# A change to a kernel

A Trainium2 kernel in raw Bass. Each change is traced through the code before it is run; then its result is given, and at the end why.

## The inputs

From the reference program:

~~~python
kernel_name = 'mk_xattn_ffn_d1_seqx_r8_78fb73'
~~~

The reference program's inputs, by name, type and shape:

~~~text
x: float32 [4, 256, 256]
itok_BxS_13_99985: int32 [4, 256]
ctx_2048: float32 [4, 256, 256]
L0_ffn_gate_w: float32 [1024, 256]
L0_ffn_gate_b: float32 [1024]
L0_ffn_val_w: float32 [1024, 256]
L0_ffn_val_b: float32 [1024]
L0_ffn_out_w: float32 [256, 1024]
L0_ffn_out_b: float32 [256]
~~~

## The kernel

This version passes the check below. Parts that the changes do not touch are left out, as marked.

~~~python
from contextlib import ExitStack
import numpy as np
import concourse.bass as bass
from concourse import mybir
ALU = mybir.AluOpType
ACT = mybir.ActivationFunctionType
AXIS_X = mybir.AxisListType.X
F32 = mybir.dt.float32
F32R = mybir.dt.float32r
BF16 = mybir.dt.bfloat16
I32 = mybir.dt.int32
P = 128
TOKENS, D = 1024, 256
E, F = 4, 256
HIDDEN = 4 * D
VOCAB = 12500
PER_EXPERT = VOCAB // E
TILES = TOKENS // P
GROUPS = 2
GT = TILES // GROUPS
GN = GT * P
KD = D // P
KH = HIDDEN // P
FB = F // P
UNITS = GROUPS * E * FB
GU = E * FB
RING = 4
AHEAD = 3
BC = 2 * HIDDEN // P
QCOLS = D + P
CH = HIDDEN // 512
EPS = 1e-5
CLIP = 1e-5
QMAX = 127.0
ROUND = 12582912.0
def unit(n):
    return n // GU, n % GU // FB, n % FB
def build(nc, x, ids, ctx_t, gate_t, val_t, out_t, gate_b, val_b, out_b, eye, out):
    with ExitStack() as stack:
        def sb(name, shape, dt):
            return stack.enter_context(nc.sbuf_tensor(name, shape, dt))
        def sem(name):
            return stack.enter_context(nc.semaphore(name))
        x_sb = sb("x_sb", [P, TILES, D], F32)
        ids_sb = sb("ids_sb", [P, TOKENS], I32)
        ident = sb("ident", [P, P], F32)
# ... lines 47 to 55 left out
        mean_var = sb("mean_var", [P, TILES, 2], F32)
        var_eps = sb("var_eps", [P, TILES], F32)
        rstd = sb("rstd", [P, TILES], F32)
        shift = sb("shift", [P, TILES], F32)
        shift2 = sb("shift2", [P, TILES], F32)
        h = sb("h", [P, TILES, D], F32)
        ht_hi = sb("ht_hi", [P, KD, TOKENS], F32R)
        ht_lo = sb("ht_lo", [P, KD, TOKENS], F32R)
# ... lines 64 to 81 left out
        out_b_sb = sb("out_b_sb", [P, D], F32)
        x1 = sb("x1", [P, TILES, D], F32)
        x1b = sb("x1b", [P, TILES, D], F32)
        stats2 = sb("stats2", [P, TILES, 6], F32)
        mean_var2 = sb("mean_var2", [P, TILES, 2], F32)
        var_eps2 = sb("var_eps2", [P, TILES], F32)
        rstd2 = sb("rstd2", [P, TILES], F32)
        h2 = h
        h2_max = sb("h2_max", [P, TILES], F32)
# ... lines 91 to 95 left out
        q_ext = sb("q_ext", [P, TILES, QCOLS], BF16)
        qt = sb("qt", [P, TILES, KD + 1, P], BF16)
        gate_act = sb("gate_act", [P, 2, HIDDEN], F32)
        hid = sb("hid", [P, 2, HIDDEN], F32)
# ... lines 100 to 105 left out
        result = sb("result", [P, TILES, D], F32)
        bank = [stack.enter_context(nc.psum_tensor(f"bank{i}", [P, 512], F32)) for i in range(8)]
        y_ps = [bank[j // 2][:, j % 2 * D:(j % 2 + 1) * D] for j in range(GT)]
        p_ps = [bank[2 + i][:, :] for i in range(RING)]
        gv_ps = [bank[2 + i][:, :] for i in range(4)]
        hidt_ps = [bank[i][:, :].bitcast(BF16).rearrange("p (k t) -> p k t", k=KH) for i in range(2)]
        ht_ps = [bank[6][:, :], bank[7][:, :]]
        qt_ps = [bank[6 + i][:, 0:QCOLS].bitcast(BF16).rearrange("p (j c) -> p j c", j=2) for i in range(2)]
        o_ps = [bank[6][:, 0:D], bank[7][:, 0:D]]
        gamma_ps = [bank[7][:, i:i + 1] for i in range(3)]
        x_in = [sem(f"x_in{i}") for i in range(3)]
        ids_in = sem("ids_in")
        eye_in = sem("eye_in")
        ctx_in = [sem(f"ctx_in{e}") for e in range(E)]
        w_in = [sem(f"w_in{i}") for i in range(3)]
        bias_in = sem("bias_in")
        out_b_in = sem("out_b_in")
        consts = sem("consts")
# ... lines 124 to 126 left out
        mask_made = sem("mask_made")
        shift_made = sem("shift_made")
        shift2_made = sem("shift2_made")
        deq_out_made = sem("deq_out_made")
        ln_chain = sem("ln_chain")
        var_ready = sem("var_ready")
        rstd_made = sem("rstd_made")
        h_made = sem("h_made")
        ht_done = sem("ht_done")
        ht_hi_made = sem("ht_hi_made")
        ht_lo_made = sem("ht_lo_made")
        ctx_hi_made = sem("ctx_hi_made")
        ctx_lo_made = [sem(f"ctx_lo_made{e}") for e in range(E)]
# ... lines 140 to 147 left out
        w_total = sem("w_total")
        gamma_chain = sem("gamma_chain")
        gamma_made = sem("gamma_made")
        above_made = sem("above_made")
# ... lines 152 to 155 left out
        x1_made = sem("x1_made")
        x1b_made = sem("x1b_made")
        var2_ready = sem("var2_ready")
        rstd2_made = sem("rstd2_made")
# ... lines 160 to 167 left out
        qt_made = sem("qt_made")
# ... lines 169 to 178 left out
        scaled_made = sem("scaled_made")
# ... lines 180 to 184 left out
        def in_group(g):
            return slice(g * GT, (g + 1) * GT)
        def flat(ap):
            return ap.rearrange("p a b -> p (a b)")
        block = stack.enter_context(nc.Block())
        @block.sync
        def _(sp):
            sp.dma_start(x_sb[:, 0:2, :], x_v[:, 0:2, :]).then_inc(x_in[0], 16)
            sp.dma_start(x_sb[:, 2:4, :], x_v[:, 2:4, :]).then_inc(x_in[1], 16)
            sp.dma_start(ident[:, :], eye).then_inc(eye_in, 16)
            sp.dma_start(ctx_sb[:, 0, :, :], ctx_t[:, 0, :, :]).then_inc(ctx_in[0], 16)
            sp.dma_start(ids_sb[:, :], ids.partition_broadcast(P)).then_inc(ids_in, 16)
            sp.dma_start(x_sb[:, in_group(1), :], x_v[:, in_group(1), :]).then_inc(x_in[2], 16)
            for e in range(1, E):
                sp.dma_start(ctx_sb[:, e, :, :], ctx_t[:, e, :, :]).then_inc(ctx_in[e], 16)
            for i, w in enumerate((gate_t, val_t, out_t)):
                sp.dma_start(w_sb[:, i, :], w).then_inc(w_in[i], 16)
            sp.dma_start(bias_sb[0:P // 2, :], gate_b).then_inc(bias_in, 16)
            sp.dma_start(bias_sb[P // 2:P, :], val_b).then_inc(bias_in, 16)
            sp.dma_start(out_b_sb[:, :], out_b.partition_broadcast(P)).then_inc(out_b_in, 16)
            sp.wait_ge(bias_parts, 3)
            sp.wait_ge(consts, 3)
            for row, part in enumerate((0, 1, 2, 0, 1, 0)):
                sp.dma_start(bias_rows[row:row + 1, :], bias_part[:, part, :]).then_inc(bias_placed, 16)
            for j in range(TILES):
                if j < TILES - 1:
                    sp.wait_ge(result_made, j + 1)
                else:
                    sp.wait_ge(last_result_made, 1)
                sp.dma_start(out_v[:, j, :], result[:, j, :]).then_inc(stored, 16)
            sp.wait_ge(stored, 16 * TILES)
        @block.gpsimd
        def _(pool):
            pool.memset(minus_half[:, :], -0.5).then_inc(consts, 1)
            pool.memset(ones[:, :], 1.0).then_inc(consts, 1)
            pool.memset(bias_rows[:, :], 0.0).then_inc(consts, 1)
            def make_rstd(first, count, variance, result, ready, need, made):
                pool.wait_ge(ready, need)
                tiles = slice(first, first + count)
                pool.tensor_tensor(result[:, tiles], variance[:, tiles], minus_half[:, 0:count],
                                   ALU.pow).then_inc(made, 1)
            def make_x1b(j):
                pool.wait_ge(out_b_in, 16)
                pool.wait_ge(x1_made, j // 2 + 1)
                pool.tensor_tensor(x1b[:, j, :], x1[:, j, :], out_b_sb[:, :], ALU.add).then_inc(x1b_made, 1)
            def rest_ctx(e):
                pool.wait_ge(ctx_hi_made, e + 1)
                pool.tensor_tensor(ctx_lo[:, e, :, :], ctx_sb[:, e, :, :], ctx_hi[:, e, :, :].bitcast(F32),
                                   ALU.subtract).then_inc(ctx_lo_made[e], 1)
            def add_result(j):
                pool.wait_ge(scaled_made, j + 1)
                pool.wait_ge(x1b_made, j + 1)
                pool.tensor_tensor(result[:, j, :], result[:, j, :], x1b[:, j, :], ALU.add).then_inc(result_made, 1)
            def round_h2(j):
                pool.wait_ge(scale_x_made, j // GT + 1)
                pool.wait_ge(h2_made, j + 1)
                pool.tensor_scalar(h2[:, j, :], h2[:, j, :], scale_x[:, j:j + 1], ROUND,
                                   ALU.mult, ALU.add).then_inc(h2_rounded, 1)
            def make_q(j):
                pool.wait_ge(h2_rounded, j + 1)
                pool.wait_ge(consts, 4)
                pool.tensor_scalar(q_ext[:, j, 0:D], h2[:, j, :], -ROUND, 1.0,
                                   ALU.add, ALU.mult).then_inc(q_made, 1)
            pool.wait_ge(consts, 1)
            make_rstd(0, 2, var_eps, rstd, var_ready, 1, rstd_made)
            make_rstd(2, 2, var_eps, rstd, var_ready, 2, rstd_made)
            pool.memset(q_ext[:, :, D:QCOLS], 0.0).then_inc(consts, 1)
            pool.wait_ge(ge_made, 1)
            pool.tensor_scalar(mask[:, 0, :], ge[:, 0, :], -1.0, 1.0, ALU.mult, ALU.add).then_inc(mask0_made, 1)
            rest_ctx(1)
            make_rstd(GT, GT, var_eps, rstd, var_ready, 3, rstd_made)
            for n in range(UNITS):
                g, e, fb = unit(n)
# ... lines 258 to 262 left out
                else:
                    pool.wait_ge(ge_made, E - 1)
                tokens = slice(g * GN, (g + 1) * GN)
                chosen = mask[:, e, tokens] if e < E - 1 else ge[:, E - 2, tokens]
                pool.tensor_tensor(gu[:, n % RING, :], gu[:, n % RING, :], chosen,
                                   ALU.mult).then_inc(silu_masked_made, 1)
                if n in (0, 2):
                    rest_ctx(n // 2 + 2)
                if n == 11:
                    make_rstd(0, GT, var_eps2, rstd2, var2_ready, 1, rstd2_made)
                if n in (12, 13):
                    make_x1b(2 * (n - 12))
                    make_x1b(2 * (n - 12) + 1)
            for j in range(GT):
                round_h2(j)
                make_q(j)
            make_rstd(GT, GT, var_eps2, rstd2, var2_ready, 2, rstd2_made)
            for j in range(TILES):
                pool.wait_ge(scale_h_made, j + 1)
# ... lines 282 to 288 left out
                if j == 1:
                    for t in range(GT, TILES):
                        round_h2(t)
                        make_q(t)
                if j in (2, 3, 4, 5):
                    make_x1b(j + 2)
                if j >= 3:
                    add_result(j - 3)
# ... lines 297 to 299 left out
        def _(act):
            nc.scalar.preload_act_table(ACT.Silu)
            def split_ctx(e):
                act.wait_ge(ctx_in[e], 16)
                act.activation(ctx_hi[:, e, :, :], ctx_sb[:, e, :, :], ACT.Copy).then_inc(ctx_hi_made, 1)
            def split_ht(g, k):
                act.wait_ge(ht_done, KD * g + k + 1)
                act.activation(ht_hi[:, k, g * GN:(g + 1) * GN], ht_ps[k], ACT.Copy).then_inc(ht_hi_made, 1)
            def sum_weights(i, c):
                act.wait_ge(w_in[i], 16)
                if i + c:
                    act.wait_ge(abs_summed, 2 * i + c)
                act.activation(w_abs[:, :], w_sb[:, i, c * 1024:(c + 1) * 1024], ACT.Abs,
                               accum_out=w_sum[:, i, c:c + 1]).then_inc(abs_summed, 1)
            def norm(j, source, rs, sh, target, made):
                act.activation(target[:, j, :], source[:, j, :], ACT.Identity, scale=rs[:, j:j + 1],
                               bias=sh[:, j:j + 1]).then_inc(made, 1)
            def copy_qt(g, b):
                act.wait_ge(qt_done, 2 * g + b + 1)
                j = g * GT + 2 * b
                act.activation(qt[:, j:j + 2, :, :].rearrange("p j k t -> p (j k t)"),
                               flat(qt_ps[b]), ACT.Copy).then_inc(qt_made, 1)
            split_ctx(0)
            split_ctx(1)
            split_ht(0, 0)
            split_ht(0, 1)
            for n in range(UNITS + 1):
                if n < UNITS:
                    act.wait_ge(p_done, n + 1)
                    if n >= RING:
                        act.wait_ge(gu_lo_made, n - RING + 1)
                    act.activation(gu[:, n % RING, :], p_ps[n % RING], ACT.Silu).then_inc(silu_made, 1)
                if n >= 1:
                    m = n - 1
                    act.wait_ge(gu_made, m + 1)
                    if m >= RING:
                        act.wait_ge(y_done, m - RING + 1)
                    act.activation(gu_hi[:, m % RING, :], gu[:, m % RING, :], ACT.Copy).then_inc(gu_hi_made, 1)
                if n == 0:
                    split_ctx(2)
                    split_ctx(3)
                if n in (1, 2):
                    act.wait_ge(shift_made, 1)
                    for j in range(GT + 2 * (n - 1), GT + 2 * n):
                        norm(j, x_sb, rstd, shift, h, h_made)
                if n == 3:
                    sum_weights(0, 0)
                    sum_weights(0, 1)
                if n == 5:
                    sum_weights(1, 0)
                if n == 4:
                    split_ht(1, 0)
                    split_ht(1, 1)
                if n == 6:
                    sum_weights(1, 1)
                if n in (8, 9):
                    sum_weights(2, n - 8)
                if n in (12, 13):
                    act.wait_ge(shift2_made, 1)
                    for j in range(2 * (n - 12), 2 * (n - 11)):
                        norm(j, x1, rstd2, shift2, h2, h2_made)
            copy_qt(0, 0)
            copy_qt(0, 1)
            def scale_output(j):
                act.wait_ge(o_done, j + 1)
                act.wait_ge(deq_out_made, j + 1)
                act.activation(result[:, j, :], o_ps[j % 2], ACT.Copy,
                               scale=deq_out[:, j:j + 1]).then_inc(scaled_made, 1)
            for j in range(TILES + 2):
                for c in range(CH):
                    if j < TILES:
                        act.wait_ge(gv_done, CH * j + c + 1)
                        act.wait_ge(deq_made, j // GT + 1)
                        if j >= 2:
                            act.wait_ge(hid_made, CH * (j - 2) + c + 1)
                        act.activation(gate_act[:, j % 2, c * 512:(c + 1) * 512], gv_ps[2 * c], ACT.Silu,
                                       scale=deq[:, j, 0:1]).then_inc(gate_made, 1)
                    if c == 0 and j >= 2:
                        m = j - 2
                        act.wait_ge(hidt_done, m + 1)
                        if m >= 2:
                            act.wait_ge(o_done, m - 1)
                        act.activation(hid_t[:, m % 2, :, :], hidt_ps[m % 2], ACT.Copy).then_inc(hidt_made, 1)
                        if j == 2:
                            copy_qt(1, 0)
                            copy_qt(1, 1)
                        if j >= 3:
                            scale_output(j - 3)
                if j == 0:
                    act.wait_ge(shift2_made, 2)
                    for t in range(GT, TILES):
                        norm(t, x1, rstd2, shift2, h2, h2_made)
        @block.vector
        def _(dve):
            count = {"ln": 0}
            def stats_of(tiles, source, st, ready=None):
                for j in tiles:
                    if ready is not None:
                        dve.wait_ge(ready, j // 2 + 1)
                    dve.bn_stats(st[:, j, :], source[:, j, :]).then_inc(ln_chain, 1)
                    count["ln"] += 1
            def variance_of(tiles, st, mv, ve, ready):
                before = count["ln"]
                for i, j in enumerate(tiles):
                    dve.wait_ge(ln_chain, before - len(tiles) + i + 1)
                    dve.bn_aggr(mv[:, j, :], st[:, j, :]).then_inc(ln_chain, 1)
                count["ln"] += len(tiles)
                dve.wait_ge(ln_chain, count["ln"])
                tiles = slice(tiles[0], tiles[-1] + 1)
                dve.tensor_scalar(ve[:, tiles], mv[:, tiles, 1], EPS, None, ALU.add).then_inc(ready, 1)
            def shift_of(g, mv, rs, sh, ready, need, made):
                dve.wait_ge(ready, need)
                tiles = in_group(g)
                dve.scalar_tensor_tensor(sh[:, tiles], mv[:, tiles, 0], -1.0, rs[:, tiles],
                                         ALU.mult, ALU.mult).then_inc(made, 1)
            def rest_ht(g, k):
                tokens = slice(g * GN, (g + 1) * GN)
                dve.wait_ge(ht_hi_made, KD * g + k + 1)
                dve.tensor_tensor(ht_lo[:, k, tokens], ht_ps[k], ht_hi[:, k, tokens].bitcast(F32),
                                  ALU.subtract).then_inc(ht_lo_made, 1)
            def rest_ctx(e):
                dve.wait_ge(ctx_hi_made, e + 1)
                dve.tensor_tensor(flat(ctx_lo[:, e, :, :]), flat(ctx_sb[:, e, :, :]),
                                  flat(ctx_hi[:, e, :, :]).bitcast(F32), ALU.subtract).then_inc(ctx_lo_made[e], 1)
            def make_ge(i):
                dve.wait_ge(ids_in, 16)
                dve.tensor_scalar(ge[:, i, :], ids_sb[:, :], float((i + 1) * PER_EXPERT), None,
                                  ALU.is_ge).then_inc(ge_made, 1)
            def make_mask(e):
                dve.wait_ge(ge_made, e + 1)
                dve.tensor_tensor(mask[:, e, :], ge[:, e - 1, :], ge[:, e, :], ALU.subtract).then_inc(mask_made, 1)
            def make_gamma(i):
                dve.wait_ge(w_total, i + 1)
                dve.tensor_scalar(gamma[:, i:i + 1], gamma_ps[i], 1.0 / (HIDDEN * D), CLIP, ALU.mult,
                                  ALU.max).then_inc(gamma_chain, 1)
                dve.wait_ge(gamma_chain, i + 1)
                dve.tensor_scalar(half[:, i:i + 1], gamma[:, i:i + 1], 0.5, None, ALU.mult).then_inc(gamma_made, 1)
                dve.tensor_scalar(neg_half[:, i:i + 1], gamma[:, i:i + 1], -0.5, None, ALU.mult).then_inc(gamma_made, 1)
                dve.reciprocal(inv_gamma[:, i:i + 1], gamma[:, i:i + 1]).then_inc(gamma_made, 1)
            def find_above(i, c):
                dve.wait_ge(gamma_made, 3 * (i + 1))
                if i:
                    dve.wait_ge(w_q_made, 4 * i)
                part = slice(c * 1024, (c + 1) * 1024)
                dve.tensor_scalar(above[:, part], w_sb[:, i, part], half[:, i:i + 1], None,
                                  ALU.is_gt).then_inc(above_made, 1)
            def quantise(i, c):
                part = slice(c * 512, (c + 1) * 512)
                dve.wait_ge(above_made, 2 * i + c // 2 + 1)
                dve.scalar_tensor_tensor(w_q[:, i, part], w_sb[:, i, part], neg_half[:, i:i + 1], above[:, part],
                                         ALU.is_lt, ALU.subtract).then_inc(w_q_made, 1)
            def split_bias():
                dve.wait_ge(bias_in, 32)
                dve.wait_ge(gamma_made, 6)
                for i in range(2):
                    rows = slice(i * P // 2, (i + 1) * P // 2)
                    dve.tensor_scalar(bias_n[rows, :], bias_sb[rows, :], inv_gamma[rows, i:i + 1], -1.0,
                                      ALU.mult, ALU.mult).then_inc(bias_chain, 1)
                dve.wait_ge(bias_chain, 2)
                dve.tensor_copy(bias_part[:, 0, :], bias_n[:, :]).then_inc(bias_parts, 1)
                dve.wait_ge(bias_parts, 1)
                dve.tensor_tensor(bias_r[:, :], bias_n[:, :], bias_part[:, 0, :], ALU.subtract).then_inc(bias_chain, 1)
                dve.wait_ge(bias_chain, 3)
                dve.tensor_copy(bias_part[:, 1, :], bias_r[:, :]).then_inc(bias_parts, 1)
                dve.wait_ge(bias_parts, 2)
                dve.tensor_tensor(bias_r2[:, :], bias_r[:, :], bias_part[:, 1, :], ALU.subtract).then_inc(bias_chain, 1)
                dve.wait_ge(bias_chain, 4)
                dve.tensor_copy(bias_part[:, 2, :], bias_r2[:, :]).then_inc(bias_parts, 1)
            def add_y(g):
                dve.wait_ge(y_done, GU * (g + 1))
                for b in range(2):
                    tiles = slice(g * GT + 2 * b, g * GT + 2 * b + 2)
                    dve.tensor_tensor(flat(x1[:, tiles, :]), flat(x_sb[:, tiles, :]), bank[b][:, :],
                                      ALU.add).then_inc(x1_made, 1)
            def find_max(g, half_of):
                tiles = slice(g * GT + 2 * half_of, g * GT + 2 * half_of + 2)
                dve.wait_ge(h2_made, tiles.stop)
                dve.tensor_reduce(h2_max[:, tiles], h2[:, tiles, :], AXIS_X, ALU.max,
                                  apply_absolute_value=True).then_inc(scale_chain, 1)
            def scales_x(g):
                tiles = in_group(g)
                c = 7 * g + 2
                dve.wait_ge(scale_chain, c)
                dve.tensor_scalar(step_x[:, tiles], h2_max[:, tiles], CLIP, 1.0 / QMAX, ALU.max,
                                  ALU.mult).then_inc(scale_chain, 1)
                dve.wait_ge(scale_chain, c + 1)
                dve.reciprocal(scale_x[:, tiles], step_x[:, tiles]).then_inc(scale_x_made, 1)
                dve.wait_ge(consts, 4)
                dve.wait_ge(scale_x_made, g + 1)
                def spread(ap, n):
                    return ap[:, tiles].unsqueeze(2).to_broadcast([P, GT, n])
                dve.tensor_copy(q_ext[:, tiles, D:D + 3], spread(scale_x, 3)).then_inc(scale_chain, 1)
                dve.wait_ge(scale_chain, c + 2)
                dve.tensor_tensor(scale_r[:, tiles], scale_x[:, tiles], q_ext[:, tiles, D], ALU.subtract).then_inc(scale_chain, 1)
                dve.wait_ge(scale_chain, c + 3)
                dve.tensor_copy(q_ext[:, tiles, D + 3:D + 5], spread(scale_r, 2)).then_inc(scale_chain, 1)
                dve.wait_ge(scale_chain, c + 4)
                dve.tensor_tensor(scale_r2[:, tiles], scale_r[:, tiles], q_ext[:, tiles, D + 3], ALU.subtract).then_inc(scale_chain, 1)
                dve.wait_ge(scale_chain, c + 5)
                dve.tensor_copy(q_ext[:, tiles, D + 5], scale_r2[:, tiles]).then_inc(coef_made, 1)
                for i in range(2):
                    ins = dve.tensor_scalar(deq[:, tiles, i], step_x[:, tiles], gamma[:, i:i + 1], -1.0, ALU.mult, ALU.mult)
                ins.then_inc(deq_made, 1)
            def gu_unit(n):
                dve.wait_ge(silu_masked_made, n + 1)
                dve.tensor_tensor(gu[:, n % RING, :], gu[:, n % RING, :], p_ps[n % RING], ALU.mult).then_inc(gu_made, 1)
            def lo_unit(n):
                dve.wait_ge(gu_hi_made, n + 1)
                if n >= RING:
                    dve.wait_ge(y_done, n - RING + 1)
                dve.tensor_tensor(gu_lo[:, n % RING, :], gu[:, n % RING, :], gu_hi[:, n % RING, :].bitcast(F32),
                                  ALU.subtract).then_inc(gu_lo_made, 1)
            first, second = [0, 1], [2, 3]
            for i, tiles in enumerate((first, second)):
                dve.wait_ge(x_in[i], 16)
                stats_of(tiles, x_sb, stats)
                variance_of(tiles, stats, mean_var, var_eps, var_ready)
            rest_ctx(0)
            for i, tiles in enumerate((first, second)):
                dve.wait_ge(rstd_made, i + 1)
                for j in tiles:
                    dve.tensor_scalar(h[:, j, :], x_sb[:, j, :], mean_var[:, j, 0:1], rstd[:, j:j + 1],
                                      ALU.subtract, ALU.mult).then_inc(h_made, 1)
            make_ge(0)
            rest_ht(0, 0)
            rest_ht(0, 1)
            dve.wait_ge(eye_in, 16)
            dve.tensor_copy(ident_bf[:, :], ident[:, :]).then_inc(ident_made, 1)
            dve.wait_ge(x_in[2], 16)
            stats_of([4, 5, 6, 7], x_sb, stats)
            variance_of([4, 5, 6, 7], stats, mean_var, var_eps, var_ready)
            between = {
                0: lambda: make_ge(1),
                1: lambda: make_ge(2),
                5: lambda: rest_ht(1, 1),
                6: lambda: find_above(0, 1),
                7: lambda: quantise(0, 1),
                8: lambda: quantise(0, 3),
                9: lambda: find_above(1, 1),
                10: lambda: stats_of(first, x1, stats2, x1_made),
                11: lambda: quantise(1, 0),
                12: lambda: quantise(1, 2),
                13: lambda: find_max(0, 1),
                14: lambda: find_above(2, 0),
                15: lambda: quantise(2, 0),
            }
            def behind(n):
                if n == 0:
                    make_mask(1)
                    shift_of(1, mean_var, rstd, shift, rstd_made, 3, shift_made)
                if n == 1:
                    make_mask(2)
                if n == 4:
                    rest_ht(1, 0)
                if n == 5:
                    make_gamma(0)
                    find_above(0, 0)
                if n == 6:
                    quantise(0, 0)
                if n == 7:
                    quantise(0, 2)
                if n == 8:
                    make_gamma(1)
                    find_above(1, 0)
                if n == 9:
                    add_y(0)
                if n == 10:
                    stats_of(second, x1, stats2, x1_made)
                    variance_of([0, 1, 2, 3], stats2, mean_var2, var_eps2, var2_ready)
                if n == 11:
                    split_bias()
                    quantise(1, 1)
                    shift_of(0, mean_var2, rstd2, shift2, rstd2_made, 1, shift2_made)
                if n == 12:
                    find_max(0, 0)
                    make_gamma(2)
                if n == 13:
                    scales_x(0)
                    quantise(1, 3)
                if n == 14:
                    find_above(2, 1)
                if n == 15:
                    quantise(2, 1)
            for n in range(UNITS):
                gu_unit(n)
                if n in between:
                    between[n]()
                lo_unit(n)
                behind(n)
            quantise(2, 2)
            add_y(1)
            def finish(j):
                dve.wait_ge(o_done, j + 1)
                dve.wait_ge(x1b_made, j + 1)
                dve.scalar_tensor_tensor(result[:, j, :], o_ps[j % 2], deq_out[:, j:j + 1], x1b[:, j, :],
                                         ALU.mult, ALU.add).then_inc(last_result_made, 1)
            for j in range(TILES):
                for c in range(CH):
# ... lines 598 to 608 left out
                                  ALU.mult).then_inc(hid_chain, 1)
                dve.wait_ge(hid_chain, 2 * j + 2)
                dve.reciprocal(scale_h[:, j:j + 1], step_h[:, j:j + 1]).then_inc(scale_h_made, 1)
                dve.tensor_scalar(deq_out[:, j:j + 1], step_h[:, j:j + 1], gamma[:, 2:3], -1.0, ALU.mult,
                                  ALU.mult).then_inc(deq_out_made, 1)
                if j == 0:
                    stats_of([4, 5, 6, 7], x1, stats2, x1_made)
                    variance_of([4, 5, 6, 7], stats2, mean_var2, var_eps2, var2_ready)
                    quantise(2, 3)
                    shift_of(1, mean_var2, rstd2, shift2, rstd2_made, 2, shift2_made)
                if j == 1:
                    find_max(1, 0)
                    find_max(1, 1)
                    scales_x(1)
            dve.wait_ge(deq_out_made, TILES)
            finish(TILES - 1)
        @block.tensor
        def _(pe):
            def transpose_h(g):
                if g:
                    pe.wait_ge(ht_lo_made, KD * g)
                pe.wait_ge(eye_in, 16)
                for k in range(KD):
                    for j in range(GT):
                        if k == 0:
                            pe.wait_ge(h_made, g * GT + j + 1)
                        last = pe.transpose(ht_ps[k][:, j * P:(j + 1) * P],
                                            h[:, g * GT + j, k * P:(k + 1) * P], ident[:, :])
                    last.then_inc(ht_done, 1)
            def product(n):
                g, e, fb = unit(n)
                tokens = slice(g * GN, (g + 1) * GN)
                if n >= RING:
                    pe.wait_ge(gu_made, n - RING + 1)
                pe.wait_ge(ctx_hi_made, e + 1)
                terms = ((ctx_hi, ht_hi), (ctx_lo, ht_hi), (ctx_hi, ht_lo))
                for i, (w, moving) in enumerate(terms):
                    for k in range(KD):
                        if i == 0:
                            pe.wait_ge(ht_hi_made, KD * g + k + 1)
                        if i == 1:
                            pe.wait_ge(ctx_lo_made[e], 1)
                        if i == 2:
                            pe.wait_ge(ht_lo_made, KD * g + k + 1)
                        last = pe.matmul(p_ps[n % RING], w[:, e, k, fb * P:(fb + 1) * P], moving[:, k, tokens],
                                         start=(i + k == 0), stop=(i == 2 and k == KD - 1))
                last.then_inc(p_done, 1)
            def project(n):
                g, e, fb = unit(n)
                first, final = n % GU == 0, n % GU == GU - 1
                pe.wait_ge(gu_lo_made, n + 1)
                for j in range(GT):
                    if first and g:
                        pe.wait_ge(x1_made, j // 2 + 1)
                    tokens = slice(j * P, (j + 1) * P)
                    pe.matmul(y_ps[j], gu_hi[:, n % RING, tokens], ctx_hi[:, e, fb, :],
                              start=first and j % 2 == 0, stop=False, skip_group_check=True)
                    pe.matmul(y_ps[j], gu_hi[:, n % RING, tokens], ctx_lo[:, e, fb, :],
                              start=False, stop=False, skip_group_check=True)
                    last = pe.matmul(y_ps[j], gu_lo[:, n % RING, tokens], ctx_hi[:, e, fb, :],
                                     start=False, stop=final and j % 2 == 1, skip_group_check=True)
                last.then_inc(y_done, 1)
            def total_weights(i):
                pe.wait_ge(abs_summed, 2 * (i + 1))
                pe.wait_ge(ht_lo_made, KD * GROUPS)
                if i == 2:
                    pe.wait_ge(gamma_chain, 2)
                pe.wait_ge(consts, 2)
                for c in range(2):
                    last = pe.matmul(gamma_ps[i], ones[:, :], w_sum[:, i, c:c + 1], start=(c == 0), stop=(c == 1))
                last.then_inc(w_total, 1)
            def transpose_q(g, b):
                pe.wait_ge(q_made, g * GT + 2 * b + 2)
                pe.wait_ge(coef_made, g + 1)
                pe.wait_ge(ident_made, 1)
                pe.wait_ge(gamma_chain, 3)
                if g:
                    pe.wait_ge(qt_made, 2 * g)
                for j in range(2):
                    for k in range(KD + 1):
                        last = pe.transpose(qt_ps[b][:, j, k * P:(k + 1) * P],
                                            q_ext[:, g * GT + 2 * b + j, k * P:(k + 1) * P], ident_bf[:, :])
                last.then_inc(qt_done, 1)
            gate_val = [w_q[:, i, :].rearrange("p (k n) -> p k n", k=KD) for i in range(2)]
            w_out = w_q[:, 2, :].rearrange("p (k n) -> p k n", k=KH)
            def gate_value(j, c):
                if j == 0:
                    pe.wait_ge(gu_made, UNITS - 2 + 2 * c)
                    pe.wait_ge(w_q_made, 8)
                    pe.wait_ge(bias_placed, 16 * 6)
                else:
                    pe.wait_ge(hid_made, CH * (j - 1) + c + 1)
                pe.wait_ge(qt_made, j // 2 + 1)
                for i in range(2):
                    for k in range(KD):
                        pe.matmul(gv_ps[2 * c + i], qt[:, j, k, :], gate_val[i][:, k, c * 512:(c + 1) * 512],
                                  start=(k == 0), stop=False)
                    last = pe.matmul(gv_ps[2 * c + i], qt[:, j, KD, :],
                                     bias_rows[:, i * HIDDEN + c * 512:i * HIDDEN + (c + 1) * 512],
                                     start=False, stop=True)
                last.then_inc(gv_done, 1)
            def transpose_hidden(j):
                if j < 2:
                    pe.wait_ge(x1_made, TILES // 2)
                else:
                    pe.wait_ge(hidt_made, j - 1)
                pe.wait_ge(hid_q_made, j + 1)
                for k in range(KH):
                    last = pe.transpose(hidt_ps[j % 2][:, k, :], hid_q[:, j % 2, k * P:(k + 1) * P], ident_bf[:, :])
                last.then_inc(hidt_done, 1)
            def output(j):
                if j == 0:
                    pe.wait_ge(w_q_made, 12)
                    pe.wait_ge(qt_made, 2 * GROUPS)
                if j >= 2:
                    pe.wait_ge(scaled_made, j - 1)
                pe.wait_ge(hidt_made, j + 1)
                for k in range(KH):
                    last = pe.matmul(o_ps[j % 2], hid_t[:, j % 2, k, :], w_out[:, k, :],
                                     start=(k == 0), stop=(k == KH - 1))
                last.then_inc(o_done, 1)
            transpose_h(0)
            for n in range(AHEAD):
                product(n)
            for n in range(UNITS):
                if n + AHEAD < UNITS:
                    product(n + AHEAD)
                project(n)
                if n == 1:
                    transpose_h(1)
                if n == 3:
                    total_weights(0)
                if n == 6:
                    total_weights(1)
                if n == 9:
                    total_weights(2)
                if n == 14:
                    transpose_q(0, 0)
                    transpose_q(0, 1)
            gate_value(0, 0)
            gate_value(0, 1)
            gate_value(1, 0)
            gate_value(1, 1)
            for j in range(TILES):
                if j + 2 < TILES:
                    gate_value(j + 2, 0)
                if j == 0:
                    transpose_q(1, 0)
                    transpose_q(1, 1)
                transpose_hidden(j)
                if j + 2 < TILES:
                    gate_value(j + 2, 1)
                output(j)
def kernel(x, itok_BxS_13_99985, ctx_2048, L0_ffn_gate_w, L0_ffn_gate_b, L0_ffn_val_w, L0_ffn_val_b,
           L0_ffn_out_w, L0_ffn_out_b):
    import concourse.bacc as bacc
    from concourse.bass_utils import run_bass_kernel_spmd
    def lay(a):
        return np.ascontiguousarray(a)
    x, ids = np.asarray(x), np.asarray(itok_BxS_13_99985)
    ctx, gate, val, wo = (np.asarray(a) for a in (ctx_2048, L0_ffn_gate_w, L0_ffn_val_w, L0_ffn_out_w))
    arrays = {
        "x": lay(x.reshape(TOKENS, D)),
        "ids": lay(ids.reshape(P, TILES).T).reshape(TOKENS),
        "ctx_t": lay(ctx.transpose(0, 2, 1).reshape(E, KD, P, F).transpose(2, 0, 1, 3)),
        "gate_t": lay(gate.T.reshape(KD, P, HIDDEN).transpose(1, 0, 2)).reshape(P, KD * HIDDEN),
        "val_t": lay(val.T.reshape(KD, P, HIDDEN).transpose(1, 0, 2)).reshape(P, KD * HIDDEN),
        "out_t": lay(wo.T.reshape(KH, P, D).transpose(1, 0, 2)).reshape(P, KH * D),
        "gate_b": lay(np.asarray(L0_ffn_gate_b).reshape(P // 2, BC)),
        "val_b": lay(np.asarray(L0_ffn_val_b).reshape(P // 2, BC)),
        "out_b": lay(np.asarray(L0_ffn_out_b)),
        "eye": np.eye(P, dtype=np.float32),
    }
    nc = bacc.Bacc("TRN2", target_bir_lowering=False, num_devices=1)
    args = [nc.dram_tensor(name, a.shape, mybir.dt.from_np(a.dtype), kind="ExternalInput").ap()
            for name, a in arrays.items()]
    out = nc.dram_tensor("out", (TOKENS, D), F32, kind="ExternalOutput").ap()
    build(nc, *args, out)
    r = run_bass_kernel_spmd(nc, [arrays], core_ids=[0])
    return r.results[0]["out"].reshape(x.shape)
~~~

## The check

Each version is built for the chip and then run in the instruction-level simulator with its race detector on. The run must end, and the outputs must be finite and agree with the reference within bounds. A version can fail by a data race, a semaphore race, a deadlock, NaN or inf, wrong values, a read of memory that it has not written, or a refusal by the build. The simulator fills memory that was never written with NaN and refuses most reads of bytes that still belong to an earlier tile. The race detector takes semaphore waits and drains, with what follows from them, as order. Queue order serves between TensorE's matmuls and transposes, except in the row-tile case below; on another engine it does not order a compute instruction's write after an earlier compute instruction's read, whatever the distance. It also counts as data races, when nothing orders them, two engines on one PSUM bank and 32-partition quadrant, reads included; two matmuls from different row tiles of one tiling mode into one bank and quadrant; and two Pool instructions in which different Q7 cores both read or both write the same 16 partitions, the cores being counted from each operand's start partition. A wait on an engine's compute instruction covers its earlier compute instructions. Most reads of SBUF or PSUM bytes last written under another tensor's name are refused, padding included.

## Change 1, to the kernel above

~~~diff
--- before.py
+++ after.py
@@ -109,7 +109,7 @@
         p_ps = [bank[2 + i][:, :] for i in range(RING)]
         gv_ps = [bank[2 + i][:, :] for i in range(4)]
         hidt_ps = [bank[i][:, :].bitcast(BF16).rearrange("p (k t) -> p k t", k=KH) for i in range(2)]
-        ht_ps = [bank[6][:, :], bank[7][:, :]]
+        ht_ps = [[bank[6][:, :], bank[7][:, :]], [bank[6][:, :], bank[6][:, :]]]
         qt_ps = [bank[6 + i][:, 0:QCOLS].bitcast(BF16).rearrange("p (j c) -> p j c", j=2) for i in range(2)]
         o_ps = [bank[6][:, 0:D], bank[7][:, 0:D]]
         gamma_ps = [bank[7][:, i:i + 1] for i in range(3)]
@@ -270,9 +270,9 @@
                     rest_ctx(n // 2 + 2)
                 if n == 11:
                     make_rstd(0, GT, var_eps2, rstd2, var2_ready, 1, rstd2_made)
-                if n in (12, 13):
-                    make_x1b(2 * (n - 12))
-                    make_x1b(2 * (n - 12) + 1)
+                if n in (13, 14):
+                    make_x1b(2 * (n - 13))
+                    make_x1b(2 * (n - 13) + 1)
             for j in range(GT):
                 round_h2(j)
                 make_q(j)
@@ -304,7 +304,7 @@
                 act.activation(ctx_hi[:, e, :, :], ctx_sb[:, e, :, :], ACT.Copy).then_inc(ctx_hi_made, 1)
             def split_ht(g, k):
                 act.wait_ge(ht_done, KD * g + k + 1)
-                act.activation(ht_hi[:, k, g * GN:(g + 1) * GN], ht_ps[k], ACT.Copy).then_inc(ht_hi_made, 1)
+                act.activation(ht_hi[:, k, g * GN:(g + 1) * GN], ht_ps[g][k], ACT.Copy).then_inc(ht_hi_made, 1)
             def sum_weights(i, c):
                 act.wait_ge(w_in[i], 16)
                 if i + c:
@@ -320,9 +320,9 @@
                 act.activation(qt[:, j:j + 2, :, :].rearrange("p j k t -> p (j k t)"),
                                flat(qt_ps[b]), ACT.Copy).then_inc(qt_made, 1)
             split_ctx(0)
-            split_ctx(1)
             split_ht(0, 0)
             split_ht(0, 1)
+            split_ctx(1)
             for n in range(UNITS + 1):
                 if n < UNITS:
                     act.wait_ge(p_done, n + 1)
@@ -338,25 +338,27 @@
                 if n == 0:
                     split_ctx(2)
                     split_ctx(3)
-                if n in (1, 2):
+                if n == 1:
                     act.wait_ge(shift_made, 1)
-                    for j in range(GT + 2 * (n - 1), GT + 2 * n):
+                    for j in range(GT, TILES):
                         norm(j, x_sb, rstd, shift, h, h_made)
-                if n == 3:
+                if n == 2:
                     sum_weights(0, 0)
                     sum_weights(0, 1)
-                if n == 5:
+                if n == 3:
                     sum_weights(1, 0)
                 if n == 4:
                     split_ht(1, 0)
+                    sum_weights(1, 1)
+                if n == 5:
+                    sum_weights(2, 0)
+                if n == 6:
                     split_ht(1, 1)
-                if n == 6:
-                    sum_weights(1, 1)
-                if n in (8, 9):
-                    sum_weights(2, n - 8)
-                if n in (12, 13):
+                if n == 7:
+                    sum_weights(2, 1)
+                if n == 13:
                     act.wait_ge(shift2_made, 1)
-                    for j in range(2 * (n - 12), 2 * (n - 11)):
+                    for j in range(GT):
                         norm(j, x1, rstd2, shift2, h2, h2_made)
             copy_qt(0, 0)
             copy_qt(0, 1)
@@ -374,21 +376,22 @@
                             act.wait_ge(hid_made, CH * (j - 2) + c + 1)
                         act.activation(gate_act[:, j % 2, c * 512:(c + 1) * 512], gv_ps[2 * c], ACT.Silu,
                                        scale=deq[:, j, 0:1]).then_inc(gate_made, 1)
+                    if c == 0 and j == 4:
+                        copy_qt(1, 1)
                     if c == 0 and j >= 2:
                         m = j - 2
                         act.wait_ge(hidt_done, m + 1)
                         if m >= 2:
                             act.wait_ge(o_done, m - 1)
                         act.activation(hid_t[:, m % 2, :, :], hidt_ps[m % 2], ACT.Copy).then_inc(hidt_made, 1)
-                        if j == 2:
-                            copy_qt(1, 0)
-                            copy_qt(1, 1)
                         if j >= 3:
                             scale_output(j - 3)
-                if j == 0:
+                if j == 1:
                     act.wait_ge(shift2_made, 2)
                     for t in range(GT, TILES):
                         norm(t, x1, rstd2, shift2, h2, h2_made)
+                if j == 3:
+                    copy_qt(1, 0)
         @block.vector
         def _(dve):
             count = {"ln": 0}
@@ -415,7 +418,7 @@
             def rest_ht(g, k):
                 tokens = slice(g * GN, (g + 1) * GN)
                 dve.wait_ge(ht_hi_made, KD * g + k + 1)
-                dve.tensor_tensor(ht_lo[:, k, tokens], ht_ps[k], ht_hi[:, k, tokens].bitcast(F32),
+                dve.tensor_tensor(ht_lo[:, k, tokens], ht_ps[g][k], ht_hi[:, k, tokens].bitcast(F32),
                                   ALU.subtract).then_inc(ht_lo_made, 1)
             def rest_ctx(e):
                 dve.wait_ge(ctx_hi_made, e + 1)
@@ -528,66 +531,64 @@
             dve.wait_ge(x_in[2], 16)
             stats_of([4, 5, 6, 7], x_sb, stats)
             variance_of([4, 5, 6, 7], stats, mean_var, var_eps, var_ready)
-            between = {
-                0: lambda: make_ge(1),
-                1: lambda: make_ge(2),
-                5: lambda: rest_ht(1, 1),
-                6: lambda: find_above(0, 1),
-                7: lambda: quantise(0, 1),
-                8: lambda: quantise(0, 3),
-                9: lambda: find_above(1, 1),
-                10: lambda: stats_of(first, x1, stats2, x1_made),
-                11: lambda: quantise(1, 0),
-                12: lambda: quantise(1, 2),
-                13: lambda: find_max(0, 1),
-                14: lambda: find_above(2, 0),
-                15: lambda: quantise(2, 0),
-            }
-            def behind(n):
+            def beside(n):
                 if n == 0:
+                    shift_of(1, mean_var, rstd, shift, rstd_made, 3, shift_made)
+                    make_ge(1)
                     make_mask(1)
-                    shift_of(1, mean_var, rstd, shift, rstd_made, 3, shift_made)
                 if n == 1:
+                    make_ge(2)
                     make_mask(2)
                 if n == 4:
                     rest_ht(1, 0)
-                if n == 5:
                     make_gamma(0)
                     find_above(0, 0)
+                if n == 5:
+                    find_above(0, 1)
+                    quantise(0, 0)
                 if n == 6:
-                    quantise(0, 0)
+                    rest_ht(1, 1)
+                    make_gamma(1)
+                    quantise(0, 1)
                 if n == 7:
                     quantise(0, 2)
+                    quantise(0, 3)
                 if n == 8:
-                    make_gamma(1)
                     find_above(1, 0)
+                    find_above(1, 1)
                 if n == 9:
-                    add_y(0)
+                    quantise(1, 0)
                 if n == 10:
-                    stats_of(second, x1, stats2, x1_made)
+                    stats_of([0, 1, 2, 3], x1, stats2, x1_made)
                     variance_of([0, 1, 2, 3], stats2, mean_var2, var_eps2, var2_ready)
                 if n == 11:
                     split_bias()
+                    make_gamma(2)
+                if n == 12:
+                    shift_of(0, mean_var2, rstd2, shift2, rstd2_made, 1, shift2_made)
                     quantise(1, 1)
-                    shift_of(0, mean_var2, rstd2, shift2, rstd2_made, 1, shift2_made)
-                if n == 12:
+                if n == 13:
                     find_max(0, 0)
-                    make_gamma(2)
-                if n == 13:
+                    find_max(0, 1)
+                if n == 14:
                     scales_x(0)
+                    quantise(1, 2)
+                if n == 15:
                     quantise(1, 3)
-                if n == 14:
-                    find_above(2, 1)
-                if n == 15:
-                    quantise(2, 1)
-            for n in range(UNITS):
-                gu_unit(n)
-                if n in between:
-                    between[n]()
-                lo_unit(n)
-                behind(n)
-            quantise(2, 2)
+            for n in range(UNITS + 1):
+                if n == GU + 2:
+                    add_y(0)
+                if n < UNITS:
+                    gu_unit(n)
+                if n >= 1:
+                    lo_unit(n - 1)
+                beside(n)
+            find_above(2, 0)
+            find_above(2, 1)
+            quantise(2, 0)
             add_y(1)
+            stats_of([4, 5, 6, 7], x1, stats2, x1_made)
+            variance_of([4, 5, 6, 7], stats2, mean_var2, var_eps2, var2_ready)
             def finish(j):
                 dve.wait_ge(o_done, j + 1)
                 dve.wait_ge(x1b_made, j + 1)
@@ -612,29 +613,27 @@
                 dve.tensor_scalar(deq_out[:, j:j + 1], step_h[:, j:j + 1], gamma[:, 2:3], -1.0, ALU.mult,
                                   ALU.mult).then_inc(deq_out_made, 1)
                 if j == 0:
-                    stats_of([4, 5, 6, 7], x1, stats2, x1_made)
-                    variance_of([4, 5, 6, 7], stats2, mean_var2, var_eps2, var2_ready)
-                    quantise(2, 3)
+                    quantise(2, 1)
                     shift_of(1, mean_var2, rstd2, shift2, rstd2_made, 2, shift2_made)
                 if j == 1:
                     find_max(1, 0)
                     find_max(1, 1)
                     scales_x(1)
+                    quantise(2, 2)
+                    quantise(2, 3)
             dve.wait_ge(deq_out_made, TILES)
             finish(TILES - 1)
         @block.tensor
         def _(pe):
-            def transpose_h(g):
+            def transpose_h(g, k):
+                pe.wait_ge(eye_in, 16)
                 if g:
-                    pe.wait_ge(ht_lo_made, KD * g)
-                pe.wait_ge(eye_in, 16)
-                for k in range(KD):
-                    for j in range(GT):
-                        if k == 0:
-                            pe.wait_ge(h_made, g * GT + j + 1)
-                        last = pe.transpose(ht_ps[k][:, j * P:(j + 1) * P],
-                                            h[:, g * GT + j, k * P:(k + 1) * P], ident[:, :])
-                    last.then_inc(ht_done, 1)
+                    pe.wait_ge(ht_lo_made, KD + k)
+                for j in range(GT):
+                    pe.wait_ge(h_made, g * GT + j + 1)
+                    last = pe.transpose(ht_ps[g][k][:, j * P:(j + 1) * P],
+                                        h[:, g * GT + j, k * P:(k + 1) * P], ident[:, :])
+                last.then_inc(ht_done, 1)
             def product(n):
                 g, e, fb = unit(n)
                 tokens = slice(g * GN, (g + 1) * GN)
@@ -670,7 +669,7 @@
                 last.then_inc(y_done, 1)
             def total_weights(i):
                 pe.wait_ge(abs_summed, 2 * (i + 1))
-                pe.wait_ge(ht_lo_made, KD * GROUPS)
+                pe.wait_ge(ht_lo_made, KD)
                 if i == 2:
                     pe.wait_ge(gamma_chain, 2)
                 pe.wait_ge(consts, 2)
@@ -682,8 +681,9 @@
                 pe.wait_ge(coef_made, g + 1)
                 pe.wait_ge(ident_made, 1)
                 pe.wait_ge(gamma_chain, 3)
+                pe.wait_ge(ht_lo_made, KD * GROUPS)
                 if g:
-                    pe.wait_ge(qt_made, 2 * g)
+                    pe.wait_ge(scaled_made, b + 1)
                 for j in range(2):
                     for k in range(KD + 1):
                         last = pe.transpose(qt_ps[b][:, j, k * P:(k + 1) * P],
@@ -719,7 +719,9 @@
             def output(j):
                 if j == 0:
                     pe.wait_ge(w_q_made, 12)
-                    pe.wait_ge(qt_made, 2 * GROUPS)
+                    pe.wait_ge(qt_made, 2)
+                if j in (2, 3):
+                    pe.wait_ge(qt_made, j + 1)
                 if j >= 2:
                     pe.wait_ge(scaled_made, j - 1)
                 pe.wait_ge(hidt_made, j + 1)
@@ -727,24 +729,24 @@
                     last = pe.matmul(o_ps[j % 2], hid_t[:, j % 2, k, :], w_out[:, k, :],
                                      start=(k == 0), stop=(k == KH - 1))
                 last.then_inc(o_done, 1)
-            transpose_h(0)
+            transpose_h(0, 0)
+            transpose_h(0, 1)
             for n in range(AHEAD):
                 product(n)
             for n in range(UNITS):
                 if n + AHEAD < UNITS:
                     product(n + AHEAD)
                 project(n)
-                if n == 1:
-                    transpose_h(1)
-                if n == 3:
+                if n == 0:
+                    transpose_h(1, 0)
                     total_weights(0)
-                if n == 6:
+                if n == 2:
+                    transpose_h(1, 1)
                     total_weights(1)
-                if n == 9:
+                if n == 5:
                     total_weights(2)
-                if n == 14:
-                    transpose_q(0, 0)
-                    transpose_q(0, 1)
+            transpose_q(0, 0)
+            transpose_q(0, 1)
             gate_value(0, 0)
             gate_value(0, 1)
             gate_value(1, 0)
@@ -752,13 +754,14 @@
             for j in range(TILES):
                 if j + 2 < TILES:
                     gate_value(j + 2, 0)
-                if j == 0:
-                    transpose_q(1, 0)
+                if j == 2:
                     transpose_q(1, 1)
                 transpose_hidden(j)
                 if j + 2 < TILES:
                     gate_value(j + 2, 1)
                 output(j)
+                if j == 1:
+                    transpose_q(1, 0)
 def kernel(x, itok_BxS_13_99985, ctx_2048, L0_ffn_gate_w, L0_ffn_gate_b, L0_ffn_val_w, L0_ffn_val_b,
            L0_ffn_out_w, L0_ffn_out_b):
     import concourse.bacc as bacc
~~~

### Trace

1. The hunks, in order.
 - `ht_ps` becomes indexed by group: group 0 uses banks 6 and 7, group 1 uses bank 6 for both k.
 - Pool: `make_x1b` moves from units 12, 13 to 13, 14.
 - ACT: `split_ctx(1)` moves after the two `split_ht(0, k)`. Norms of tiles 4..7 all run at n=1. `sum_weights` moves to n=2, 3, 4, 5, 7. `split_ht(1, 0)` is at n=4 and `split_ht(1, 1)` at n=6. Group 0 norms are all at n=13.
 - ACT tail: `copy_qt(1, 1)` moves to j=4 before `hid_t`, `copy_qt(1, 0)` to the end of j=3, and the second norms to j=1.
 - DVE: `between`/`behind` become `beside`; `lo_unit` lags one trip; `add_y(0)` runs at trip 10; parts of `quantise(2, ...)` move to the tail.
 - PE: `transpose_h(g, k)` is split. `total_weights` moves to n=0, 2, 5 and now waits `ht_lo_made` 2. `transpose_q` waits `ht_lo_made` 4 and, for g=1, `scaled_made` b+1. `output` waits change. `transpose_q(1, 0)` follows `output(1)`, and `transpose_q(1, 1)` comes before `transpose_hidden(2)`.

2. Start-up. ACT does `split_ctx(0)`, `split_ht(0,0)`, `split_ht(0,1)`, `split_ctx(1)`. PE needs `ctx_hi_made` 1 for products 0 and 1, and 2 for product 2. Neither split_ht needs expert 1, and Pool's `rest_ctx(1)` waits `ctx_hi_made` 2. The count order is still expert order, so this closes.

3. The lagged loop. At trip 1 DVE does `gu_unit(1)`, then `lo_unit(0)`. `gu_unit(1)` needs `silu_masked_made` 2, which needs ACT's Silu(1), which needs `p_done` 2. Products 0..3 precede `project(0)`, so `project(0)` waiting `gu_lo_made` 1 forms no cycle. At trip 4 ACT's Silu(4) needs `gu_lo_made` 1 and `p_done` 5; product(4) is issued at PE n=1. The last trip, 16, runs only `lo_unit(15)`, so this closes too.

4. Group 1 transposes. `transpose_h(1,0)` waits `ht_lo_made` 2 and `h_made` 5..8. The norms come from ACT n=1 after `shift_made`, which `beside(0)` gives after `rstd_made` 3. `transpose_h(1,1)` overwrites bank 6 after `pe.wait_ge(ht_lo_made, KD + k)` = 3, that is after `rest_ht(1, 0)`. That DVE read itself waited `ht_hi_made` 3, so ACT's read is covered. Bank 6 reuse holds.

5. Bank 7, gamma columns. `total_weights(0)` waits `ht_lo_made` 2, so the group 0 readers of bank 7 are finished. DVE's `make_gamma(0)` reads `gamma_ps[0]` in bank 7 after `w_total` 1, at `beside(4)`, right after `rest_ht(1, 0)`. Is it ordered with `total_weights(1)`, whose matmul writes column 1 of the same bank?

6. Waits before `total_weights(1)` on PE:
 - product(5): `gu_made` 2.
 - project(2): `gu_lo_made` 3, from DVE trip 3.
 - transpose_h(1,1): `h_made` 8 and `ht_lo_made` 3.
 - its own: `abs_summed` 4, `ht_lo_made` 2, `consts` 2. The line `if i == 2: pe.wait_ge(gamma_chain, 2)` skips i=1.
 The latest DVE instruction covered is `rest_ht(1, 0)`, one before `make_gamma(0)`. Through ACT, `sum_weights(1, 1)` at n=4 follows waits `gu_made` 4, `gu_lo_made` 1 and `ht_done` 3; none reaches `make_gamma(0)`.

7. The other direction: `make_gamma(0)` waits only `w_total` 1, met by `total_weights(0)`, so it does not wait for the second matmul. Before the change, PE reached `total_weights(1)` after `project(6)`, which waits `gu_lo_made` 7. That `lo_unit(6)` came after `make_gamma(0)` in `behind(5)`, and the move loses that cover. The columns differ, but the Trainium skill's PSUM page says accesses by two engines to one bank and quadrant collide whether or not the bytes are the same, reads included. Both span all 128 partitions, so this PE write and DVE read are an unordered pair.

8. `total_weights(2)` waits `gamma_chain` 2, past `make_gamma(1)` in `beside(6)`. `abs_summed` 6 comes from ACT n=7, needing `p_done` 8, and product(7) is at PE n=4. product(8) at PE n=5 needs `ht_lo_made` 4 from `beside(6)`, fed by ACT n=6 with `p_done` 7. This part neither races nor stalls.

9. Group boundary. project(8) waits `x1_made` 1 and 2. `add_y(0)` at trip 10 comes before `gu_unit(10)` and after `lo_unit(8)` of trip 9, and waits `y_done` 8, from project(7), which needs `gu_lo_made` 8. No cycle. Statistics at trip 10 feed Pool's rstd at unit 11 and `shift_of` at trip 12; ACT's norms at n=13 and `find_max` at trip 13 follow. Pool's `make_x1b` at 13, 14 waits `x1_made`, already given.

10. Tail. `transpose_q(1,0)` follows `output(1)` and waits `scaled_made` 1, given by `scale_output(0)` at ACT j=3. `copy_qt(1, 0)` at the end of j=3 waits `qt_done` 3 and gives `qt_made` 3, so `gate_value(4, 0)` can go.

11. `transpose_q(1,1)` waits `pe.wait_ge(scaled_made, b + 1)` = 2. The second increment is `scale_output(1)`, run at ACT j=4. At j=4, c=0 the code first runs `copy_qt(1, 1)`, which waits `qt_done` 4, and only afterwards `scale_output(j - 3)`. `qt_done` stands at 3 until `transpose_q(1,1)` finishes. In the printed lines `scaled_made` has no other producer. So PE waits for ACT and ACT for PE, and the tail stops for ever.

12. Left-out lines cover Pool's mask waits and DVE's hidden-quantisation code; neither decisive pair lies there.

13. Two faults stand. The unordered bank 7 pair is reached around unit 4, and no semaphore path orders it on any schedule. The circular wait is also certain, but comes at j=4 of the tail, long after. The expected first report is the data race between `total_weights(1)` and `make_gamma(0)`; if the detector somehow let that pass, the run would hang instead.

Verdict before the run: it fails with a data race (chance of passing: 2 in 100).

### Result

The version failed with a data race.

~~~text
PsumBankConflict: PSUM bank conflict (core 0): PE WRITE(bank7) and the earlier DVE READ(bank7) both use PSUM bank 7, partitions 0-31, and nothing orders them: the earlier instruction is DVE instruction #44 and engine PE is only synchronized with DVE instructions through #43.
Prior Instruction I-628 : DVE TensorScalarPtr wait:S[w_total]>=1 out=[dt.float32@gamma_set:[[3, 128], [1, 1]]] in=[dt.float32@bank7_set:[[512, 128], [1, 1]], 0.000003814697265625, 0.00001] op0=AluOpType.mult reverse0=False op1=AluOpType.max reverse1=False apply_transpose=False is_tensor_scalar_addr=False is_scalar_tensor_tensor=False is_tensor_tensor_scan=False negate_second_output=False  update:S[gamma_chain]++1
Current Instruction I-1118 :  PE Matmult wait:S[consts]>=2 out=[dt.float32@bank7_set+1:[[512, 128], [1, 1]]] in=[dt.float32@w_sum_set+2:[[6, 128], [1, 1]], dt.float32@ones_set:[[128, 128], [1, 128]]] start_tensor_calc=True stop_tensor_calc=False tile_size=(128, 128) tile_position=(0, 0) 
~~~

## Trying a fix

Steps 6 and 7 found it: I-628, DVE instruction #44, is `make_gamma(0)`; I-1118 opens `total_weights(1)`, while PE's cover ends at #43, `rest_ht(1, 0)`. Step 11's circular wait also needs mending, and `scale_output(1)` sits behind `hidt_done` 3, so both transpose and copy must move.

~~~diff
--- before.py
+++ after.py
@@ -377,6 +377,4 @@
                         act.activation(gate_act[:, j % 2, c * 512:(c + 1) * 512], gv_ps[2 * c], ACT.Silu,
                                        scale=deq[:, j, 0:1]).then_inc(gate_made, 1)
-                    if c == 0 and j == 4:
-                        copy_qt(1, 1)
                     if c == 0 and j >= 2:
                         m = j - 2
@@ -391,6 +389,6 @@
                     for t in range(GT, TILES):
                         norm(t, x1, rstd2, shift2, h2, h2_made)
-                if j == 3:
-                    copy_qt(1, 0)
+                if j in (3, 4):
+                    copy_qt(1, j - 3)
         @block.vector
         def _(dve):
@@ -671,6 +669,6 @@
                 pe.wait_ge(abs_summed, 2 * (i + 1))
                 pe.wait_ge(ht_lo_made, KD)
-                if i == 2:
-                    pe.wait_ge(gamma_chain, 2)
+                if i:
+                    pe.wait_ge(gamma_chain, i)
                 pe.wait_ge(consts, 2)
                 for c in range(2):
@@ -755,12 +753,10 @@
                 if j + 2 < TILES:
                     gate_value(j + 2, 0)
-                if j == 2:
-                    transpose_q(1, 1)
                 transpose_hidden(j)
                 if j + 2 < TILES:
                     gate_value(j + 2, 1)
                 output(j)
-                if j == 1:
-                    transpose_q(1, 0)
+                if j in (1, 2):
+                    transpose_q(1, j - 1)
 def kernel(x, itok_BxS_13_99985, ctx_2048, L0_ffn_gate_w, L0_ffn_gate_b, L0_ffn_val_w, L0_ffn_val_b,
            L0_ffn_out_w, L0_ffn_out_b):
~~~

`gamma_chain` 1 comes directly after `rest_ht(1, 0)`, which PE already awaits, so the added wait closes no cycle. In the tail, `transpose_hidden(2)` lets ACT reach `scale_output(1)`; its count 2 frees bank 7 for `transpose_q(1, 1)` after `output(2)`. The copy at the end of ACT's j=4 gives `qt_made` 4 before `output(3)` and `gate_value(6, 0)` need it. The remaining risk is likely in left-out waits or a third hidden conflict. Chance of passing: 88 in 100.

The patched version passed the check.

The run confirms that the patched version passes; it was not run on a chip. It cures the race: PE waits for the very read of bank 7. It keeps the early `total_weights(1)`, giving up its freedom to run before that read, and the place of `transpose_q(1, 1)` ahead of `transpose_hidden(2)`. The circular wait never showed in a run, and no run tested the tail hunks alone. The printed lines show no other place to mend.

## Why change 1 failed

The rule, from the Trainium skill's PSUM page: two engines on one bank and quadrant must be ordered, even on different columns.

In the earlier passing kernel, `project(6)` supplied that order. It waited `gu_lo_made` 7, and `lo_unit(6)` follows `make_gamma(0)` in `behind(5)`.

The result on a chip could be harmed: that page reports a PE write overlapping a VectorE read raising `PSUM_COLLISION`, with the reader mostly getting wrong data. Whether the two would overlap in time was not run.

The trace in hindsight. The trace's verdict was right. Steps 6 and 7 decided it: the last covered DVE instruction is one short of the read.

Step 11's circular wait was not run, since the race stopped the version first; the printed lines support it. The patched version lacks it: the transpose follows `output(2)` and the copy ends trip j=4. Moving only the copy would not do, because ACT at j=4 waits `hidt_done` 3 before `scale_output(1)`, and `transpose_hidden(2)`, which gives it, stood behind that transpose.

Step 12 says what the left-out lines hold, which is an inference; both decisive pairs stand in printed lines.

To carry over. When a matmul into a shared PSUM bank is moved earlier, recount which instruction of the reading engine its remaining waits reach; a different column of the bank needs the same ordering, and a later unit's wait may have been supplying it.
